# A change to a kernel

A Trainium2 kernel in raw Bass. Each change is traced through the code before it is run; then its result is given, and at the end why.

## The inputs

From the reference program:

~~~python
kernel_name = 'mk_adaln_d4_jaxref_r8_5e1dcc'
~~~

The reference program's inputs, by name, type and shape:

~~~text
L0_attn_hidden_states: float32 [4, 512, 256]
L0_attn_conv_w: float32 [8192, 1, 4]
L0_attn_w_qkv: float32 [256, 8192]
L0_attn_w_z: float32 [256, 4096]
L0_attn_w_b: float32 [256, 32]
L0_attn_w_a: float32 [256, 32]
L0_attn_w_out: float32 [4096, 256]
L0_attn_dt_bias: float32 [32]
L0_attn_A_log: float32 [32]
L0_attn_norm_w: float32 [128]
L0_ffn_gate_w: float32 [16, 256]
L0_ffn_w1: bfloat16 [16, 176, 256]
L0_ffn_w2: bfloat16 [16, 256, 176]
L0_ffn_w3: bfloat16 [16, 176, 256]
L0_ffn_sw1: bfloat16 [352, 256]
L0_ffn_sw2: bfloat16 [256, 352]
L0_ffn_sw3: bfloat16 [352, 256]
L0_c: float32 [4, 256]
L0_wmod: float32 [256, 1536]
L1_attn_wq: float32 [256, 3072]
L1_attn_wkv_a: float32 [256, 128]
L1_attn_kv_norm_w: float32 [64]
L1_attn_wkv_b: float32 [64, 4096]
L1_attn_wo: float32 [2048, 256]
L1_ffn_wq_gate: int32 [704, 256]
L1_ffn_s_gate: float32 [704]
L1_ffn_wq_up: int32 [704, 256]
L1_ffn_s_up: float32 [704]
L1_ffn_wq_down: int32 [256, 704]
L1_ffn_s_down: float32 [256]
L1_c: float32 [4, 256]
L1_wmod: float32 [256, 1536]
L2_attn_Wq_w: float32 [256, 256]
L2_attn_Wq_b: float32 [256]
L2_attn_Wo_w: float32 [256, 256]
L2_attn_Wo_b: float32 [256]
L2_attn_rms_w: float32 [256]
L2_ffn_select_weight: float32 [8, 256, 8]
L2_ffn_select_mean_diff: float32 [8, 256]
L2_ffn_imp_center: float32 [8]
L2_ffn_imp_slope: float32 [8]
L2_ffn_lora_update: float32 [8, 256, 8]
L2_ffn_lora_degen: float32 [8, 256, 8]
L2_ffn_bias_w: float32 [8, 256]
L2_ffn_debias_w: float32 [8, 256]
L2_c: float32 [4, 256]
L2_wmod: float32 [256, 1536]
L3_attn_Wq: float32 [256, 256]
L3_attn_Wk: float32 [256, 256]
L3_attn_Wv: float32 [256, 256]
L3_attn_Wo: float32 [256, 256]
L3_ffn_W1: float32 [1024, 256]
L3_ffn_W2: float32 [256, 1024]
L3_ffn_W3: float32 [1024, 256]
L3_c: float32 [4, 256]
L3_wmod: float32 [256, 1536]
~~~

## The kernel

This version passes the check below. Parts that the changes do not touch are left out, as marked.

~~~python
from contextlib import ExitStack
import numpy as np
import concourse.bass as bass
from concourse import mybir
ALU = mybir.AluOpType
ACT = mybir.ActivationFunctionType
AX_X = mybir.AxisListType.X
F32 = mybir.dt.float32
BF16 = mybir.dt.bfloat16
I32 = mybir.dt.int32
P = 128
NB, S, D = 4, 512, 256
LAYERS = 4
NC = S // P
# ... lines 15 to 17 left out
KH, RPH, DH = 16, 2, 128
# ... lines 19 to 26 left out
LN_N, LN_S, LN_H = 8, 8, 8
# ... lines 28 to 30 left out
def after(eng, sem, count):
    if count > 0:
        eng.wait_ge(sem, count)
def row_bc(col, n):
    return col.unsqueeze(2).to_broadcast([col.shape[0], col.shape[1], n])
def mask_bc(mask, k):
    return mask.unsqueeze(1).to_broadcast([mask.shape[0], k, mask.shape[1]])
# ... lines 38 to 43 left out
    def sb(self, name, shape, dt=F32):
        return self.ctx.enter_context(self.nc.sbuf_tensor(f"{self.name}_{name}", shape, dt))
# ... lines 46 to 62 left out
        sb = lambda n, s, dt=F32: ctx.enter_context(nc.sbuf_tensor(n, s, dt))
# ... lines 64 to 79 left out
        self.nhalf = sb("nhalf", [P, 2 * NB * NC])
        self.phalf = sb("phalf", [P, NB * NC])
        self.bank = [ctx.enter_context(nc.psum_tensor(f"bank{i}", [P, 512], F32)) for i in range(8)]
def opening(k):
    nc, d = k.nc, k.dram
    with Phase(nc, "mod") as ph:
# ... lines 86 to 91 left out
        c_in, silu, w_in = ph.sem("c_in"), ph.sem("silu"), [ph.sem(f"w_in{l}") for l in range(LAYERS)]
# ... lines 93 to 165 left out
def layernorm(k, layer, half, loads=None, fill=None):
    nc = k.nc
    NT = NB * NC
    with Phase(nc, f"ln{layer}{half}") as ph:
# ... lines 170 to 175 left out
        normed, turned, kept, gate_in = ph.sem("normed"), ph.sem("turned"), ph.sem("kept"), ph.sem("gate_in")
        with nc.Block() as block:
# ... lines 178 to 225 left out
            def _(act):
                for b in range(NB):
                    act.wait_ge(turned, NC * (b + 1))
                    for f in range(KD):
                        act.activation(k.hT[:, f, b, :], k.bank[2 * f + b % 2][:, :], ACT.Identity,
                                       bias=k.mod[:, layer, 2 * half, f, b:b + 1],
                                       scale=k.mod[:, layer, 2 * half + 1, f, b:b + 1]).then_inc(kept, 1)
# ... lines 233 to 252 left out
def delta_gates(k, gates, rates):
    nc, d = k.nc, k.dram
    H = KH * RPH
    with Phase(nc, "gates") as ph:
# ... lines 257 to 268 left out
        sig, ex_s, turned, row_s, stored = (ph.sem(n) for n in ("sig", "ex", "turned", "row", "stored"))
# ... lines 270 to 362 left out
HEADS = range(RPH)
# ... lines 364 to 373 left out
def delta_pipeline(k, ph, gates, rates):
    nc, d = k.nc, k.dram
    sb, sem = ph.sb, ph.sem
# ... lines 377 to 379 left out
    cv = sb("conv_v", [P, RPH, TAPS])
    wo = sb("wo", [P, RPH, D])
    wob = sb("wo_gated", [P, RPH, NB, D])
    nw = sb("norm_w", [P, 1])
    kq = sb("kq", [P, 2, 2, NB, S])
    vr = sb("v", [P, RPH, NB, S])
    zs = sb("zs", [P, 2, NB, RPH, DH])
    kt = sb("k_tok", [P, 2, NC - 1, NB, DH])
    cg = sb("cur_gates", [P, 2, RPH, 5, NC, NB])
    ss = sb("ss", [P, 2, 2, NC, NB])
# ... lines 390 to 396 stand in the diff
    nG = sb("nG", [P, 2, RPH, NC, NB])
# ... lines 398 to 404 stand in the diff
    ar = [sb(f"rates{j}", [P, NB * P]) for j in HEADS]
    small = lambda name: [sb(f"{name}{j}", [P, NB, HALF]) for j in HEADS]
# ... lines 407 to 413 stand in the diff
    hs = [{n: sem(f"{n}{j}") for n in names} for j in HEADS]
    bank = k.bank
    b4 = lambda i: bank[i][:, :].rearrange("p (b n) -> p b n", b=NB)
    Q_BANK, S_BANK, PJ_A, PJ_B, R_BANK = (0, 7), (1, 2), 3, 4, (5, 6)
    halves = (slice(0, HALF), slice(HALF, P))
    LO, HI = halves
    TS, CT, EYE = (3, 0, 2, 0, 2, 0), 1, 3
    MOVED = (slice(1, 4, 2), slice(0, 2), slice(1, 3), slice(0, 2))
# ... lines 422 to 435 left out
    def turned(q, n):
        return 2 * NC * max(q, 0) + n
# ... lines 438 to 459 left out
    def project(pe, q, n):
        N = count(q, n)
        if n == 0:
            after(pe, s["v_cv"], N)
            after(pe, s["vz_in"], 32 * q)
        elif n == 1:
            after(pe, s["a_sq"], 2 * NC * q)
        elif n <= V_ITEMS:
            after(pe, s["v_cv"], N - 1)
        else:
            pe.wait_ge(s["v_cv"], N)
        if n == V_ITEMS:
            after(pe, s["kq_in"], 32 * q)
        w = wvz[:, :, n // NB * DH:(n // NB + 1) * DH] if n < V_ITEMS else \
            wkq[:, :, DH:2 * DH] if n < V_ITEMS + K_ITEMS else wkq[:, :, 0:DH]
        for kk in range(KD):
            last = pe.matmul(pj_bank(n), w[:, kk, :], k.hT[:, kk, n % NB, :], start=(kk == 0), stop=(kk == KD - 1))
        last.then_inc(s["t_pj"], 1)
    def project_z(pe, q, m):
        if m == 0:
            pe.wait_ge(s["v_cv"], count(q, V_ITEMS))
        elif m == 4:
            pe.wait_ge(s["a_sq"], turned(q, NC))
        else:
            pe.wait_ge(s["a_z"], 2 * NC * q + m)
        for i in range(2):
            for kk in range(KD):
                last = pe.matmul(bank[PJ_B][:, i * D:(i + 1) * D],
                                 k.hT[:, kk, 2 * (m % 2) + i, m // 2 * P:(m // 2 + 1) * P],
                                 wvz[:, kk, RPH * DH:], start=(kk == 0), stop=(kk == KD - 1))
        last.then_inc(s["t_zp"], 1)
    def turn_kq(pe, q, n):
        if n == 0:
            after(pe, s["a_z"], 2 * NC * q + 4)
            pe.wait_ge(s["a_si"], count(q, V_ITEMS + K_ITEMS))
        if n == NC:
            after(pe, s["a_z"], 2 * NC * q + 8)
            pe.wait_ge(s["a_si"], count(q, ITEMS))
        after(pe, s["a_sq"], turned(q, n) if n % NC or q < 0 else 0)
        f = key if n < NC else query
        each_turned(pe, PJ_B, lambda b: f((q + 1) % 2, n % NC, b)).then_inc(s["t_kq"], 1)
# ... lines 501 to 507 left out
        par, c = next_par(t), next_chunk(t)
# ... lines 509 to 511 left out
        par, c = next_par(t), next_chunk(t)
# ... lines 513 to 585 left out
        par, c = rec_par(t), rec_chunk(t)
# ... lines 587 to 599 left out
        par, c = rec_par(t), rec_chunk(t)
        pe.wait_ge(hs[j]["a_zs"], t + 1)
        each(pe, R_BANK[j], lambda b: query(par, c, b), lambda b: St[j][:, b, :]).then_inc(hs[j]["t_qs"], 1)
    def pu(pe, t, j):
# ... lines 604 to 608 left out
        each(pe, R_BANK[j], lambda b: pto[j][:, b, :], lambda b: zz[j][:, b, :]).then_inc(h["t_pu"], 1)
    def ku(pe, t, j):
        h, par, c = hs[j], rec_par(t), rec_chunk(t)
# ... lines 612 to 616 left out
        each(pe, R_BANK[j], lambda b: kt[:, par, c, b, :], lambda b: x0[j][:, b, :]).then_inc(h["t_ku"], 1)
    def y_turn(pe, t, j, more=True):
        h = hs[j]
        pe.wait_ge(h["p_y2"], t + 1)
        if more:
            pe.wait_ge(s["a_qk"] if j else s["v_kk"], t + 1)
        each_turned(pe, R_BANK[j], lambda b: yy[j][:, b, :]).then_inc(h["t_yt"], 1)
    def w_out(pe, t, j):
        c = rec_chunk(t)
        for i in HEADS: pe.wait_ge(hs[i]["a_yt"], t + 1)
        if c == 0:
            pe.wait_ge(s["p_wb"], t // NC + 1)
        for b in range(NB):
            last = pe.matmul(bank[R_BANK[b // 2]][:, (b % 2) * D:(b % 2 + 1) * D], ww[j][:, b, :],
                             wob[:, j, b, :], start=(j == 0 and b % 2 == 0), stop=(j == RPH - 1 and b % 2 == 1),
                             skip_group_check=True)
        if j == RPH - 1:
            last.then_inc(s["t_wo"], 1)
    def tensor_stage(pe, t):
        q, a = t // NC, t % NC
        old = rec_chunk(t) > 0
        flip(pe, t)
# ... lines 639 to 645 stand in the diff
        if old:
            for j in HEADS: ks(pe, t, j)
# ... lines 648 to 661 stand in the diff
            for j in HEADS: qs(pe, t, j)
# ... lines 663 to 669 stand in the diff
        if a == 0: project(pe, q, 4)
        if a == 1:
            project_z(pe, q, 2)
            project(pe, q, 10)
# ... lines 674 to 701 stand in the diff
        N = count(q, n)
        act.wait_ge(s["t_pj"], N + 1)
        if n % NB == 0 and n < V_ITEMS:
            act.wait_ge(hs[n // NB]["t_vt"], NC * q + 1)
        if n == V_ITEMS and q >= 0:
            for j in HEADS: act.wait_ge(hs[j]["t_ks"], carried(NC * q))
        if n == V_ITEMS + K_ITEMS and q >= 0:
            for j in HEADS: act.wait_ge(hs[j]["t_qs"], carried(NC * q))
        act.activation(raw(q, n), pj_bank(n), ACT.Copy, scale=taps(n)[:, TAPS - 1:TAPS]).then_inc(s["a_pj"], 1)
    def silu(act, q, n):
        N = count(q, n)
        act.wait_ge(s["v_cv"], N + 1)
        act.activation(raw(q, n), raw(q, n), ACT.Silu).then_inc(s["a_si"], 1)
    def silu_z(act, q, m):
        act.wait_ge(s["t_zp"], 2 * NC * q + m + 1)
# ... lines 717 to 731 stand in the diff
        if c == 0:
            after(act, s["p_vec"], t // NC)
        after(act, h["t_z"], t)
        after(act, h["v_x0"], carried(t - 1))
        for b in range(NB):
            last = act.activation(vs[j][:, b, :], bank[R_BANK[j]][:, b * P:(b + 1) * P], ACT.Copy,
                                  scale=vsc[:, par, c, b:b + 1])
# ... lines 739 to 762 left out
    def corner_copy(act, t, j):
        act.wait_ge(s["t_u12"], t + 1)
        act.activation(ttb[j][LO, :, HI], pow_bank(j)[halves[j], :, :], ACT.Copy).then_inc(hs[j]["a_u12"], 1)
    def qk_copy(act, t):
        act.wait_ge(s["t_qk"], order(t) + 1)
# ... lines 768 to 776 stand in the diff
        h = hs[j]
# ... lines 778 to 805 stand in the diff
        if a == 0:
            silu(act, q, 0)
            tap(act, q, 2)
        if a == 1: silu_z(act, q, 1)
# ... lines 810 to 816 stand in the diff
            silu(act, q, 1)
            tap(act, q, 3)
        if a == 1:
            silu(act, q, 8)
            tap(act, q, 9)
# ... lines 822 to 828 stand in the diff
            silu(act, q, 2)
            tap(act, q, 4)
        if a == 1:
            silu(act, q, 9)
            silu_z(act, q, 2)
            tap(act, q, 10)
        if a == 2:
# ... lines 836 to 872 stand in the diff
        for i in range(1, TAPS):
            if i > 1:
                dve.wait_ge(s["v_cs"], 2 * N + i - 1)
            y = raw(q, n)[:, i:S]
            dve.scalar_tensor_tensor(y, pj_bank(n)[:, 0:S - i], taps(n)[:, TAPS - 1 - i:TAPS - i], y,
                                     ALU.mult, ALU.add).then_inc(s["v_cs" if i < TAPS - 1 else "v_cv"], 1)
# ... lines 879 to 885 stand in the diff
        dve.tensor_scalar(sse[:, par, 0, :, :], ss[:, par, 0, :, :], 1.0e-6, None, ALU.add).then_inc(s["v_sse"], 1)
        dve.wait_ge(s["v_sse"], 2 * n + 1)
        dve.reciprocal(rec[:, par, 0, :, :], sse[:, par, 0, :, :]).then_inc(s["v_vec"], 1)
        dve.wait_ge(s["v_vec"], 7 * n + 1)
        dve.wait_ge(s["p_cg"], n + 1)
        for j in HEADS:
            dve.tensor_tensor(R[:, par, j, :, :], cg[:, par, j, 1, :, :], rec[:, par, 0, :, :], ALU.mult).then_inc(s["v_vec"], 1)
            dve.tensor_scalar(nG[:, par, j, :, :], cg[:, par, j, 2, :, :], -1.0, None, ALU.mult).then_inc(s["v_vec"], 1)
        dve.wait_ge(s["v_vec"], 7 * n + 5)
        for j in HEADS:
            dve.tensor_tensor(RU[:, par, j, :, :], R[:, par, j, :, :], cg[:, par, j, 3, :, :], ALU.mult).then_inc(s["v_vec"], 1)
    def query_vectors(dve, q):
        par, n = (q + 1) % 2, max(q, 0)
# ... lines 899 to 907 stand in the diff
    def kk_mask(dve, t):
        dve.wait_ge(s["t_kk"], order(t) + 1)
        for j in HEADS: after(dve, hs[j]["p_nt"], t + 1)
        dve.tensor_tensor(kkm[:, :, :], b4(R_BANK[0]), mask_bc(k.neglt[:, :], NB), ALU.mult).then_inc(s["v_kk"], 1)
    def decay(dve, t, j):
        h = hs[j]
        dve.wait_ge(h["ar_in"], 16 * (order(t) + 1))
        dve.wait_ge(h["p_in"], order(t) + 1)
        after(dve, h["p_nt"], t + 1)
        after(dve, h["p_pt"], t + 1)
        dve.tensor_tensor_scan(et[j][:, :, :].rearrange("p b n -> p (b n)"), ar[j][:, :],
                               inj[j][:, :, :].rearrange("p b n -> p (b n)"), 0.0, ALU.mult, ALU.add)\
            .then_inc(h["v_et"], 1)
    def start_power(dve, t, j):
        h = hs[j]
        dve.wait_ge(h["v_et"], order(t) + 1)
        dve.wait_ge(s["v_kk"], order(t) + 1)
# ... lines 925 to 933 left out
        old, new, add = turn[j][:, TS[i], :, :], turn[j][:, TS[i + 1], :, :], turn_bank(j)[:, :, T_AT[i], :]
# ... lines 935 to 944 left out
        h, par, c = hs[j], rec_par(t), rec_chunk(t)
# ... lines 946 to 952 left out
        h, par, c = hs[j], rec_par(t), rec_chunk(t)
# ... lines 954 to 957 left out
        h, par, c = hs[j], rec_par(t), rec_chunk(t)
# ... lines 959 to 961 left out
    def output(dve, t, j):
# ... lines 963 to 974 left out
        else:
            after(dve, h["t_yt"], t)
            dve.tensor_tensor(yy[j][:, :, :], b4(R_BANK[j]), z, ALU.mult).then_inc(h["v_y"], 1)
    def state(dve, t, j):
        h, c = hs[j], rec_chunk(t)
        dve.wait_ge(h["t_ku"], open_chunks(t))
        if c:
            dve.wait_ge(h["p_sd"], inner_chunks(t))
            dve.tensor_tensor(St[j][:, :, :], St[j][:, :, :], b4(R_BANK[j]), ALU.add).then_inc(h["v_s"], 1)
        else:
            after(dve, h["t_qs"], carried(t))
            dve.tensor_copy(St[j][:, :, :], b4(R_BANK[j])).then_inc(h["v_s"], 1)
    def collect(dve, t):
        c = rec_chunk(t)
        dve.wait_ge(s["t_wo"], t + 1)
# ... lines 990 to 992 left out
        last.then_inc(s["v_acc"], 1)
    def vector_stage(dve, t):
# ... lines 995 to 998 left out
        if a == 2: convolve(dve, q, 12)
# ... lines 1000 to 1002 left out
        if a == 0: convolve(dve, q, 1)
        if a == 1: convolve(dve, q, 8)
        if a == 2: convolve(dve, q, 13)
        for j in HEADS: grow(dve, t, 1, j)
        if a == 0: convolve(dve, q, 2)
        if a:
# ... lines 1009 to 1047 stand in the diff
        pool.tensor_copy(cg[:, par, :, :, :, :].rearrange("p j i c b -> p (j i c b)"),
                         gates[:, bass.ds(RPH * kh, RPH), :, :, :].rearrange("p j i c b -> p (j i c b)"))\
            .then_inc(s["p_cg"], 1)
    def injected(pool, t, j):
        after(pool, hs[j]["v_et"], t)
        if next_chunk(t) == 0:
            pool.wait_ge(s["v_vec"], 7 * (max(t // NC, 0) + 1))
        pool.tensor_tensor(inj[j][:, :, :], mask_bc(k.ident[:, :], NB), row_bc(R[:, next_par(t), j, next_chunk(t), :], P),
                           ALU.mult).then_inc(hs[j]["p_in"], 1)
    def off_diagonal(pool, t, j):
# ... lines 1058 to 1063 left out
        pool.tensor_tensor(off[j][halves[j], :, :], kkm[LO, :, HI], et[j][LO, :, HI], ALU.mult).then_inc(h["p_nt"], 1)
    def scores(pool, t, j):
# ... lines 1066 to 1069 left out
        pool.tensor_tensor(pto[j][:, :, :], qkm[:, :, :], et[j][:, :, :], ALU.mult).then_inc(h["p_pt"], 1)
    def faded(pool, t, j):
        h, par, c = hs[j], rec_par(t), rec_chunk(t)
        after(pool, h["v_s"], open_chunks(t - 1))
        pool.wait_ge(h["t_qs"], carried(t))
        pool.tensor_tensor(St[j][:, :, :], St[j][:, :, :], row_bc(cg[:, par, j, 4, c, :], P), ALU.mult)\
            .then_inc(h["p_sd"], 1)
    def rms(pool, t):
# ... lines 1078 to 1111 stand in the diff
        for j in HEADS:
            last = pool.tensor_tensor(wob[:, j, :, :], mask_bc(wo[:, j, :], NB), k.gate[:, 0, :, :], ALU.mult)
        last.then_inc(s["p_wb"], 1)
    def pool_stage(pool, t, kh):
# ... lines 1116 to 1122 left out
        pool.wait_ge(hs[1]["p_nt"], t + 1)
        if inner:
            for j in HEADS: faded(pool, t, j)
# ... lines 1126 to 1133 stand in the diff
            sp.dma_start(wkq[:, :, :], d["L0_wkq"][0]).then_inc(s["kq_in"], 16)
            sp.dma_start(ckq[:, :, :], d["L0_ckq"][0]).then_inc(s["kq_in"], 16)
            sp.dma_start(wvz[:, :, :], d["L0_wvz"][0]).then_inc(s["vz_in"], 16)
# ... lines 1137 to 1143 left out
            sp.wait_ge(s["v_cv"], K_ITEMS + Q_ITEMS)
# ... lines 1145 to 1159 left out
        def _(act):
# ... lines 1161 to 1164 left out
            act.wait_ge(s["init_s"], len(zeroed))
# ... lines 1166 to 1169 left out
        def _(dve):
            for n in range(V_ITEMS, ITEMS):
                convolve(dve, -1, n)
            for n in range(2 * NC):
                norms(dve, -1, n)
            dve.wait_ge(s["init_s"], len(zeroed))
            key_vectors(dve, -1)
            query_vectors(dve, -1)
            for j in HEADS: decay(dve, -1, j)
            kk_mask(dve, -1)
            for j in HEADS: start_power(dve, -1, j)
        @block.gpsimd
        def _(pool):
            for v in zeroed:
                pool.memset(v[tuple([slice(None)] * len(v.shape))], 0.0).then_inc(s["init_s"], 1)
            pool.memset(kq[:, 1, :, :, S - P:], 0.0)
            pool.memset(gates[:, KH * RPH:, :, :, :], 0.0)
            pool.wait_ge(s["init_s"], len(zeroed))
# ... lines 1188 to 1194 stand in the diff
            @block.sync
            def _(sp):
                for t in range(STAGES):
# ... lines 1198 to 1207 left out
                    if a == 2:
                        sp.wait_ge(s["t_pj"], count(q, ITEMS))
                        sp.wait_ge(s["v_cv"], count(q, ITEMS))
# ... lines 1211 to 1268 left out
        sl = ph.sb("silu", [P, 2, S])
# ... lines 1270 to 1273 left out
        bank = k.bank
# ... lines 1275 to 1329 left out
        sl = ph.sb("silu", [P, 2, S])
# ... lines 1331 to 1338 left out
        bank = k.bank
# ... lines 1340 to 1412 left out
def experts(k):
# ... lines 1414 to 1416 left out
    with Phase(nc, "moe") as ph:
# ... lines 1418 to 1420 left out
        hs = ph.sb("h_split", [P, 3, KD, NB, S], BF16)
        shT = ph.sb("sharesT", [P, NB, S], BF16)
        with Phase(nc, "route") as p2:
# ... lines 1424 to 1435 left out
            st, shr, turned, kept = (p2.sem(n) for n in ("st", "shr", "turned", "kept"))
# ... lines 1437 to 1568 left out
def hadamard_mlp(k):
    nc, d = k.nc, k.dram
    with Phase(nc, "hmlp") as ph:
        w = ph.sb("w", [P, KD, 2, HID3])
        dw = ph.sb("dw", [P, NH3, D])
        with Phase(nc, "fwht") as p2:
            va = p2.sb("va", [P, KD, HID3])
            vb = p2.sb("vb", [P, KD, HID3])
            w2_in, up_in, stage, turned, kept = (p2.sem(n) for n in ("w2_in", "up_in", "stage", "turned", "kept"))
# ... lines 1578 to 1582 left out
            with nc.Block() as block:
# ... lines 1584 to 1608 left out
                def _(act):
                    for i in range(NH3 // 2):
                        act.wait_ge(turned, i + 1)
                        act.activation(dw[:, 2 * i:2 * i + 2, :].rearrange("p m n -> p (m n)"), k.bank[i][:, :], ACT.Copy,
                                       scale=HID3 ** -0.5).then_inc(kept, 1)
            p2.clear()
        gated_mlp(k, "hmlp_run", NH3, float_up(k, w), dw)
def attend(k, tag, heads, group, qT, kT, values, oT, blocks=None):
    nc = k.nc
    with Phase(nc, tag) as ph:
# ... lines 1619 to 1626 left out
        rl = ph.sb("rec", [P, 2, NC])
        scored, maxed, expd, scaled = (ph.sem(n) for n in ("scored", "maxed", "expd", "scaled"))
        turned, kept, summed, out = (ph.sem(n) for n in ("turned", "kept", "summed", "out"))
        bmax, bsum, rec, share = (ph.sem(n) for n in ("bmax", "bsum", "rec", "share"))
# ... lines 1631 to 1633 left out
        bank = k.bank
# ... lines 1635 to 1640 left out
        with nc.Block() as block:
# ... lines 1642 to 1683 left out
            def _(dve):
# ... lines 1685 to 1715 left out
                def scale(h, t):
# ... lines 1717 to 1747 left out
            def _(act):
                def exponent(h, t):
# ... lines 1750 to 1756 left out
                    act.activation(row(h, t), bank[t][:, 0:keys(t)], ACT.Exp, bias=mx[:, h % 2, t:t + 1],
                                   accum_out=l[:, h % 2, t:t + 1]).then_inc(expd, 1)
# ... lines 1759 to 1803 left out
def latent_attention(k):
    nc, d = k.nc, k.dram
    HG = 2
    with Phase(nc, "mla") as ph:
# ... lines 1808 to 1861 left out
        ss = ph.sb("ss", [P, 3, NC])
# ... lines 1863 to 1875 left out
        with nc.Fori(0, NB) as b:
            with Phase(nc, "mla_prep") as p2:
                names = "ht kv raw sq sse rs nrm nw rot rots lat kt ktt vps qa qx qn qs qc qd".split()
                s = {n: p2.sem(n) for n in names}
                with nc.Block() as block:
# ... lines 1881 to 1924 left out
                    def _(pool):
# ... lines 1926 to 1928 left out
                        x0, x1 = raw[:, :, RANK:RANK + DR // 2], raw[:, :, RANK + DR // 2:P]
# ... lines 1930 to 1944 left out
                        dve.tensor_scalar(ss[:, 1, :], ss[:, 0, :], 1.0 / RANK, 1.0e-6, ALU.mult, ALU.add).then_inc(s["sse"], 1)
# ... lines 1946 to 1978 left out
def rotary_prep(k, w, keys, values):
    nc, d = k.nc, k.dram
    G = P // DK2
    with Phase(nc, "rot_prep") as ph:
        htok = ph.sb("htok", [P, 2, NC, D])
# ... lines 1984 to 1987 left out
        ss = ph.sb("ss", [P, 3, NB, NC])
# ... lines 1989 to 1991 left out
        tk, tok, sq, sse, rs = (ph.sem(n) for n in ("tk", "tok", "sq", "sse", "rs"))
# ... lines 1993 to 1995 left out
        bank = k.bank
# ... lines 1997 to 2109 left out
def rotary_attend(k, w, keys, values):
    nc = k.nc
    with Phase(nc, "rot_att") as ph:
# ... lines 2113 to 2116 left out
        rec = ph.sb("rec", [P, 2, NC, HPG])
# ... lines 2118 to 2120 left out
        scored, maxed, turned, shifted = (ph.sem(n) for n in ("scored", "maxed", "turned", "shifted"))
# ... lines 2122 to 2125 left out
        bank = k.bank
# ... lines 2127 to 2152 left out
        with nc.Block() as block:
            @block.tensor
            def _(pe):
# ... lines 2156 to 2220 left out
                def project(b):
                    pe.wait_ge(kept, KD * (b + 1))
                    for i in range(2):
                        u = ("out", b, i)
                        ring_free(pe, u)
                        for t in (2 * i, 2 * i + 1):
                            for kk in range(KD):
                                last = pe.matmul(ring(u)[:, (t % 2) * D:(t % 2 + 1) * D], oT[:, kk, t * P:(t + 1) * P],
                                                 w["wo"][:, kk, :], start=(kk == 0), stop=(kk == KD - 1))
                        last.then_inc(projected, 1)
# ... lines 2231 to 2295 left out
            def _(act):
                def exponent(G, n):
# ... lines 2298 to 2301 left out
                    act.activation(e[:, G % 2 * HPG + i, at:at + width], ring(("exp", G, st, i))[:, 0:width], ACT.Exp,
                                   scale=DK2 ** -0.5).then_inc(expd, 1)
# ... lines 2304 to 2362 left out
        bank = k.bank
# ... lines 2364 to 2402 left out
def block_attend(k, w, keys, queries, values):
# ... lines 2404 to 2406 left out
    with Phase(nc, "blk_att") as ph:
# ... lines 2408 to 2413 left out
        scored, maxed, turned, shifted = (ph.sem(n) for n in ("scored", "maxed", "turned", "shifted"))
# ... lines 2415 to 2418 left out
        bank = k.bank
# ... lines 2420 to 2452 left out
        with nc.Block() as block:
            @block.tensor
            def _(pe):
# ... lines 2456 to 2516 left out
                def project(b):
                    pe.wait_ge(shaped, HPG * (b + 1))
                    for i in range(2):
                        u = ("out", b, i)
                        ring_free(pe, u)
                        for t in (2 * i, 2 * i + 1):
                            for g in range(HPG):
                                last = pe.matmul(ring(u)[:, (t % 2) * D:(t % 2 + 1) * D], oT[:, b % 2, g, t * P:(t + 1) * P],
                                                 w["wo"][:, g, :], start=(g == 0), stop=(g == HPG - 1))
                        last.then_inc(projected, 1)
# ... lines 2527 to 2545 left out
            def _(dve):
# ... lines 2547 to 2568 left out
                def shape(G):
# ... lines 2570 to 2631 left out
def block_attention(k):
    nc, d = k.nc, k.dram
    with Phase(nc, "blk") as ph:
# ... lines 2635 to 2640 left out
        with Phase(nc, "blk_in") as p2:
            for n, s in (("wkq", [P, KD, 2 * HPG, P]), ("wv", [P, KD, D]), ("own", [P, S])):
                w[n] = p2.sb(n, s)
            def loads(sp):
                for n, src in (("wkq", "L3_wkq"), ("wv", "L3_wv"), ("own", "block_own"), ("seen", "block_seen"),
                               ("wo", "L3_wo"), ("blocks", "block_sums"), ("lift", "block_lift")):
                    sp.dma_start(w[n][tuple([slice(None)] * len(w[n].shape))], d[src]).then_inc(loaded, 16)
# ... lines 2648 to 2656 left out
def low_rank_update(k):
    nc, d = k.nc, k.dram
    N, R = LN_N, LN_N * LN_S
    with Phase(nc, "lora") as ph:
        wu = ph.sb("wu", [P, KD, P])
        md = ph.sb("md", [P, KD, 2 * N])
        shared = ph.sb("shared", [P, KD, P])
        mb = ph.sb("mean", [P, N, D])
# ... lines 2665 to 2671 stand in the diff
        sq = ph.sb("sq", [P, NC, R])
        sc = ph.sb("score", [P, NC, N])
        gt = ph.sb("gate", [P, NC, N])
        m8 = ph.sb("max8", [P, NC, 8])
        key = ph.sb("key", [P, NC, 8])
        mr = ph.sb("marked", [P, NC, N])
# ... lines 2678 to 2682 left out
        def loads(sp):
            for dst, src in ((wu, "L2_wu"), (md, "L2_md"), (dg, "L2_degen")):
                sp.dma_start(dst[tuple([slice(None)] * len(dst.shape))], d[src]).then_inc(loaded, 16)
# ... lines 2686 to 2690 left out
        with nc.Block() as block:
            @block.vector
            def _(dve):
# ... lines 2694 to 2697 left out
                for kk in range(KD):
                    dve.tensor_tensor(shared[:, kk, :].rearrange("p (n s) -> p n s", s=LN_S),
                                      wu[:, kk, :].rearrange("p (n s) -> p n s", s=LN_S), row_bc(md[:, kk, :], LN_S), ALU.mult).then_inc(made, 1)
        ph.clear()
        names = "tk tok pr df nn ssq sco st sig top keys mark pick bt btc out tmp fin".split()
        with Phase(nc, "lora_run") as p2:
            s = {n: p2.sem(n) for n in names}
            pr_bank = [k.bank[i][:, :].rearrange("p (t n) -> p t n", t=NC) for i in (2, 6)]
            with nc.Block() as block:
# ... lines 2707 to 2741 left out
                        if b + 2 < NB:
                            tokens(b + 2)
                            projected(b + 2)
# ... lines 2745 to 2754 stand in the diff
                        after(act, s["sco"], 2 * b)
                        act.activation(sq[:, :, :], pr_bank[b % 2][:, :, 0:R], ACT.Square).then_inc(s["ssq"], 1)
                    def distances(b, t):
                        act.wait_ge(s["df"], NC * b + t + 1)
                        after(act, s["nn"], NC * b + t)
                        for n in range(N):
                            last = act.activation(junk[:, n, :], diff[:, t % 2, n, :], ACT.Square,
                                                  accum_out=nd[:, b % 2, 0, t, n:n + 1])
# ... lines 2763 to 2783 left out
                    act.activation(bT[:, :, :].rearrange("p t n -> p (t n)"), k.bank[3][:, :], ACT.Copy).then_inc(s["btc"], 1)
                @block.vector
                def _(dve):
# ... lines 2787 to 2793 stand in the diff
                        after(dve, s["sig"], b)
                        dve.tensor_reduce(sc[:, :, :], sq[:, :, :].rearrange("p t (n s) -> p t n s", s=LN_S), AX_X, ALU.add)\
                            .then_inc(s["sco"], 1)
                        dve.wait_ge(s["nn"], NC * (b + 1))
                        dve.reciprocal(nd[:, b % 2, 1, :, :], nd[:, b % 2, 0, :, :]).then_inc(s["sco"], 1)
# ... lines 2799 to 2801 left out
                        dve.tensor_tensor(sc[:, :, :], sc[:, :, :], mask_bc(sl[:, 1, :], NC), ALU.subtract).then_inc(s["st"], 1)
                        dve.wait_ge(s["st"], 4 * b + 2)
                        dve.tensor_tensor(sc[:, :, :], sc[:, :, :], mask_bc(sl[:, 0, :], NC), ALU.mult).then_inc(s["st"], 2)
                    def choose(b):
# ... lines 2806 to 2816 left out
                        dve.tensor_scalar(bb[:, :, R:R + N], mr[:, :, :], -2.0, None, ALU.is_equal).then_inc(s["pick"], 1)
                        dve.wait_ge(s["pick"], 2 * b + 1)
                        for t in range(NC):
                            last = dve.tensor_tensor(bb[:, t, 0:R].rearrange("p (n s) -> p n s", s=LN_S),
                                                     pr_bank[b % 2][:, t, R:P].rearrange("p (n s) -> p n s", s=LN_S),
                                                     row_bc(bb[:, t, R:R + N], LN_S),
                                                     ALU.mult)
                        last.then_inc(s["pick"], 1)
# ... lines 2825 to 2838 stand in the diff
                    for t in range(NC): spread(0, t)
                    for b in range(NB):
# ... lines 2841 to 2849 left out
                    dve.wait_ge(s["fin"], 6 * NB)
# ... lines 2851 to 2872 left out
def constants(bf16):
# ... lines 2874 to 2895 left out
    scale = f32((DN + DR) ** -0.5)
# ... lines 2897 to 2910 left out
def layout(x):
# ... lines 2912 to 2921 left out
    split = lambda a, n: a.reshape(KD, P, KH, n * DH)
# ... lines 2923 to 2998 left out
~~~

## The check

Each version is built for the chip and then run in the instruction-level simulator with its race detector on. The run must end, and the outputs must be finite and agree with the reference within bounds. A version can fail by a data race, a semaphore race, a deadlock, NaN or inf, wrong values, a read of memory that it has not written, or a refusal by the build. The simulator fills memory that was never written with NaN and refuses most reads of bytes that still belong to an earlier tile. The race detector takes semaphore waits and drains, with what follows from them, as order. Queue order serves between TensorE's matmuls and transposes, except in the row-tile case below; on another engine it does not order a compute instruction's write after an earlier compute instruction's read, whatever the distance. It also counts as data races, when nothing orders them, two engines on one PSUM bank and 32-partition quadrant, reads included; two matmuls from different row tiles of one tiling mode into one bank and quadrant; and two Pool instructions in which different Q7 cores both read or both write the same 16 partitions, the cores being counted from each operand's start partition. A wait on an engine's compute instruction covers its earlier compute instructions. Most reads of SBUF or PSUM bytes last written under another tensor's name are refused, padding included.

## Change 1, to the kernel above

~~~diff
--- before.py
+++ after.py
@@ -390,7 +390,6 @@
     sse = sb("sse", [P, 2, 2, NC, NB])
     rec = sb("rec", [P, 2, 2, NC, NB])
     vsc = sb("vscale", [P, 2, NC, NB])
-    fh = sb("fh", [P, 2, NC, NB])
     f2 = sb("f2", [P, 2, NC, NB])
     R = sb("R", [P, 2, RPH, NC, NB])
     RU = sb("RU", [P, 2, RPH, NC, NB])
@@ -398,7 +397,7 @@
     kkm = sb("kkm", [P, NB, P])
     qkm = sb("qkm", [P, NB, P])
     ms = sb("ms", [P, RPH, NB])
-    rho = sb("rho", [P, 3, RPH, NB])
+    rho = sb("rho", [P, 2, RPH, NB])
     per = lambda name: [sb(f"{name}{j}", [P, NB, P]) for j in HEADS]
     inj, et, vs, ttb = per("inj"), per("et"), per("vs"), per("ttb")
     pto, x0, zz, ww, yy, St = per("pto"), per("x0"), per("zz"), per("ww"), per("yy"), per("S")
@@ -407,7 +406,7 @@
     c0, c_odd, c_even, off = small("c0"), small("c_odd"), small("c_even"), small("off")
     turn = [sb(f"turned{j}", [P, 4, NB, HALF]) for j in HEADS]
     names = """vz_in kq_in wo_in init_s t_pj t_zp t_kq t_c t_q t_inv t_t11 t_xs t_u12 t_kk t_qk t_wo a_pj a_si a_z a_sq
-        a_qk v_cs v_cv v_ss v_sse v_vec v_q v_wo v_kk v_acc p_cg p_vec p_fs p_fh p_wb p_r p_rho""".split()
+        a_qk v_cs v_cv v_ss v_sse v_vec v_q v_wo v_kk v_acc p_cg p_vec p_wb p_r p_rho""".split()
     s = {n: sem(n) for n in names}
     names = """ar_in t_flip t_vt t_ks t_z t_qs t_pu t_ku t_yt a_ct a_c a_inv a_t11 a_xs a_u12 a_vs a_zs a_ms a_yt
         v_et v_u v_t v_w v_t0 v_x0 v_u2 v_qs v_o v_y v_s p_y2 p_in p_nt p_pt p_sd""".split()
@@ -639,7 +638,7 @@
         if a == 0: project(pe, q, 0)
         if a == 1: project_z(pe, q, 0)
         if a == 2: project(pe, q, 12)
-        if a == 3: project_z(pe, q, 6)
+        if a == 3: project_z(pe, q, 5)
         for j in HEADS: v_turn(pe, t, j)
         next_power(pe, t, 0)
         next_turned(pe, t, 0)
@@ -648,14 +647,14 @@
         if a == 0: project(pe, q, 1)
         if a == 1: project(pe, q, 8)
         if a == 2: project(pe, q, 13)
-        if a == 3: project_z(pe, q, 7)
+        if a == 3: project_z(pe, q, 6)
         next_power(pe, t, 1)
         next_turned(pe, t, 1)
         for j in HEADS: z_prod(pe, t, j)
         if a == 0: project(pe, q, 2)
         if a == 1: project_z(pe, q, 1)
         if a == 2: turn_kq(pe, q, 0)
-        if a == 3: turn_kq(pe, q, 4)
+        if a == 3: project_z(pe, q, 7)
         next_power(pe, t, 2)
         next_turned(pe, t, 2)
         if old:
@@ -663,7 +662,7 @@
         if a == 0: project(pe, q, 3)
         if a == 1: project(pe, q, 9)
         if a == 2: project(pe, q, 14)
-        if a == 3: turn_kq(pe, q, 5)
+        if a == 3: turn_kq(pe, q, 4)
         next_power(pe, t, 3)
         next_turned(pe, t, 3)
         for j in HEADS: pu(pe, t, j)
@@ -674,28 +673,26 @@
         if a == 2:
             turn_kq(pe, q, 1)
             project(pe, q, 15)
-        if a == 3: turn_kq(pe, q, 6)
+        if a == 3: turn_kq(pe, q, 5)
         next_power(pe, t, 4)
         next_turned(pe, t, 4)
         if a:
             for j in HEADS: ku(pe, t, j)
-        if a == 0:
-            project(pe, q, 5)
-            project(pe, q, 6)
+        if a == 0: project(pe, q, 5)
         if a == 1: project_z(pe, q, 3)
-        if a == 2:
-            turn_kq(pe, q, 2)
-            turn_kq(pe, q, 3)
-        if a == 3: turn_kq(pe, q, 7)
+        if a == 2: turn_kq(pe, q, 2)
+        if a == 3: turn_kq(pe, q, 6)
         inverse(pe, t)
         kk_prod(pe, t)
         qk_prod(pe, t)
+        if a == 0: project(pe, q, 6)
         if a == 1: project(pe, q, 11)
-        if a == 2: project_z(pe, q, 4)
+        if a == 2: turn_kq(pe, q, 3)
+        if a == 3: turn_kq(pe, q, 7)
         corner_left(pe, t)
         for j in HEADS: y_turn(pe, t, j)
         if a == 0: project(pe, q, 7)
-        if a == 2: project_z(pe, q, 5)
+        if a == 2: project_z(pe, q, 4)
         corner(pe, t)
         for j in HEADS: w_out(pe, t, j)
     def tap(act, q, n):
@@ -717,15 +714,20 @@
         for j in HEADS: after(act, hs[j]["v_y"], NC * q + m // 2)
         out = zs[:, m // 2 % 2, 2 * (m % 2):2 * (m % 2) + 2, :, :].rearrange("p b j n -> p (b j n)")
         act.activation(out, bank[PJ_B][:, :], ACT.Silu).then_inc(s["a_z"], 1)
+    def sq_to(n):
+        return (zz if n % NC > 1 else ww)[n % 2][:, :, :]
     def squares(act, q, n):
         par, N = (q + 1) % 2, turned(q, n)
         act.wait_ge(s["t_kq"], N + 1)
         if n < NC - 1:
             act.activation(kt[:, par, n, :, :], b4(PJ_B), ACT.Copy)
         if q >= 0:
-            act.wait_ge(s["t_wo"], NC * q + (2 if n < NC else 3))
-        after(act, s["v_ss"], N - 1)
-        act.activation(ww[n % 2][:, :, :], b4(PJ_B), ACT.Square).then_inc(s["a_sq"], 1)
+            if n % NC < 2:
+                act.wait_ge(s["t_wo"], NC * q + (2 if n < NC else 3))
+            else:
+                act.wait_ge(hs[n % 2]["a_ms"], NC * q + (3 if n < NC else 4))
+        after(act, s["v_ss"], N - 3)
+        act.activation(sq_to(n), b4(PJ_B), ACT.Square).then_inc(s["a_sq"], 1)
     def v_scaled(act, t, j):
         h, par, c = hs[j], rec_par(t), rec_chunk(t)
         act.wait_ge(h["t_vt"], t + 1)
@@ -768,9 +770,11 @@
         for j in HEADS: after(act, hs[j]["p_pt"], t + 1)
         act.activation(qkm[:, :, :], b4(R_BANK[1]), ACT.Copy).then_inc(s["a_qk"], 1)
     def z_copy(act, t, j):
-        h = hs[j]
+        h, q, a = hs[j], t // NC, t % NC
         act.wait_ge(h["t_z"], t + 1)
         after(act, h["t_pu"], t)
+        if a == 0: after(act, s["v_ss"], 2 * NC * q)
+        if a == 3: act.wait_ge(s["v_ss"], turned(q, NC))
         after(act, h["v_u2"], open_chunks(t - 1))
         act.activation(zz[j][:, :, :], b4(R_BANK[j]), ACT.Copy).then_inc(h["a_zs"], 1)
     def mean_sq(act, t, j):
@@ -778,28 +782,29 @@
         act.wait_ge(h["v_y"], t + 1)
         after(act, s["p_rho"], t)
         for b in range(NB):
-            last = act.activation(zz[j][:, b, :], yy[j][:, b, :], ACT.Square, accum_out=ms[:, j, b:b + 1])
+            last = act.activation(zz[j][:, b, :], yy[j][:, b, :], ACT.Square, scale=DH ** -0.5,
+                                  accum_out=ms[:, j, b:b + 1])
         last.then_inc(h["a_ms"], 1)
     def y_copy(act, t, j):
         q, a = t // NC, t % NC
         act.wait_ge(hs[j]["t_yt"], t + 1)
         if a > 1:
-            act.wait_ge(s["v_ss"], turned(q, NC if a == 2 else 2 * NC))
+            act.wait_ge(s["v_ss"], turned(q, 2 if a == 2 else NC + 2))
         act.activation(ww[j][:, :, :], b4(R_BANK[j]), ACT.Copy).then_inc(hs[j]["a_yt"], 1)
     def scalar_stage(act, t):
         q, a = t // NC, t % NC
         for j in HEADS: turned_start(act, t, j)
+        if a == 0: tap(act, q, 0)
+        if a == 2: tap(act, q, 12)
         for j in HEADS: v_scaled(act, t, j)
-        if a == 0: tap(act, q, 0)
         if a == 1: silu_z(act, q, 0)
-        if a == 2: tap(act, q, 12)
-        if a == 3: silu_z(act, q, 6)
+        if a == 3: silu_z(act, q, 5)
         for j in HEADS: keep_power(act, t, 0, j)
         for j in HEADS: keep_turned(act, t, 0, j)
         if a == 0: tap(act, q, 1)
         if a == 1: tap(act, q, 8)
         if a == 2: tap(act, q, 13)
-        if a == 3: silu_z(act, q, 7)
+        if a == 3: silu_z(act, q, 6)
         for j in HEADS: keep_power(act, t, 1, j)
         for j in HEADS: keep_turned(act, t, 1, j)
         for j in HEADS: z_copy(act, t, j)
@@ -810,7 +815,7 @@
         if a == 2:
             silu(act, q, 12)
             squares(act, q, 0)
-        if a == 3: squares(act, q, 4)
+        if a == 3: silu_z(act, q, 7)
         for j in HEADS: keep_power(act, t, 2, j)
         for j in HEADS: keep_turned(act, t, 2, j)
         if a == 0:
@@ -822,7 +827,7 @@
         if a == 2:
             silu(act, q, 13)
             tap(act, q, 14)
-        if a == 3: squares(act, q, 5)
+        if a == 3: squares(act, q, 4)
         for j in HEADS: keep_power(act, t, 3, j)
         for j in HEADS: keep_turned(act, t, 3, j)
         if a == 0:
@@ -836,37 +841,36 @@
             silu(act, q, 14)
             squares(act, q, 1)
             tap(act, q, 15)
-        if a == 3: squares(act, q, 6)
+        if a == 3: squares(act, q, 5)
         for j in HEADS: mean_sq(act, t, j)
         if a == 0:
             silu(act, q, 3)
             tap(act, q, 5)
             silu(act, q, 4)
-            tap(act, q, 6)
         if a == 1:
             silu(act, q, 10)
             silu_z(act, q, 3)
-        if a == 2:
-            squares(act, q, 2)
-            squares(act, q, 3)
-        if a == 3: squares(act, q, 7)
+        if a == 2: squares(act, q, 2)
+        if a == 3: squares(act, q, 6)
         for j in HEADS: first_block(act, t, j)
         for j in HEADS: diagonal(act, t, j)
         qk_copy(act, t)
+        if a == 0: tap(act, q, 6)
         if a == 1: tap(act, q, 11)
-        if a == 2: silu_z(act, q, 4)
+        if a == 2: squares(act, q, 3)
+        if a == 3: squares(act, q, 7)
         for j in HEADS: left_copy(act, t, j)
         for j in HEADS: y_copy(act, t, j)
         if a == 0:
             silu(act, q, 5)
+            tap(act, q, 7)
+        if a == 2: silu_z(act, q, 4)
+        for j in HEADS: corner_copy(act, t, j)
+        if a == 0:
             silu(act, q, 6)
-            tap(act, q, 7)
+            silu(act, q, 7)
         if a == 1: silu(act, q, 11)
-        if a == 2:
-            silu_z(act, q, 5)
-            silu(act, q, 15)
-        for j in HEADS: corner_copy(act, t, j)
-        if a == 0: silu(act, q, 7)
+        if a == 2: silu(act, q, 15)
     def convolve(dve, q, n):
         N = count(q, n)
         dve.wait_ge(s["a_pj"], N + 1)
@@ -879,7 +883,7 @@
     def norms(dve, q, n):
         N = turned(q, n)
         dve.wait_ge(s["a_sq"], N + 1)
-        dve.tensor_reduce(ss[:, (q + 1) % 2, n // NC, n % NC, :], ww[n % 2][:, :, :], AX_X, ALU.add).then_inc(s["v_ss"], 1)
+        dve.tensor_reduce(ss[:, (q + 1) % 2, n // NC, n % NC, :], sq_to(n), AX_X, ALU.add).then_inc(s["v_ss"], 1)
     def key_vectors(dve, q):
         par, n = (q + 1) % 2, max(q, 0)
         dve.wait_ge(s["v_ss"], turned(q, NC))
@@ -899,9 +903,7 @@
         dve.wait_ge(s["v_ss"], turned(q, 2 * NC))
         dve.tensor_scalar(sse[:, par, 1, :, :], ss[:, par, 1, :, :], 1.0e-6, None, ALU.add).then_inc(s["v_sse"], 1)
         dve.wait_ge(s["v_sse"], 2 * n + 2)
-        dve.reciprocal(rec[:, par, 1, :, :], sse[:, par, 1, :, :]).then_inc(s["v_q"], 1)
-        dve.wait_ge(s["v_q"], 2 * n + 1)
-        dve.tensor_scalar(f2[:, par, :, :], rec[:, par, 1, :, :], 1.0 / (DH * DH), None, ALU.mult).then_inc(s["v_q"], 1)
+        dve.tensor_scalar(f2[:, par, :, :], sse[:, par, 1, :, :], 1.0e-6 * DH, None, ALU.mult).then_inc(s["v_q"], 1)
     def scaled_out(dve, q):
         dve.wait_ge(s["wo_in"], 16 * (q + 1))
         dve.tensor_scalar(wo[:, :, :], wo[:, :, :], nw[:, 0:1], None, ALU.mult).then_inc(s["v_wo"], 1)
@@ -1009,39 +1011,40 @@
             for j in HEADS: update(dve, t, j)
         for j in HEADS: grow(dve, t, 2, j)
         if a == 2: norms(dve, q, 0)
-        if a == 3: norms(dve, q, 4)
         if old:
             for j in HEADS: q_state(dve, t, j)
         if a == 0: convolve(dve, q, 3)
         if a == 1: convolve(dve, q, 9)
         if a == 2: convolve(dve, q, 14)
-        if a == 3: norms(dve, q, 5)
+        if a == 3: norms(dve, q, 4)
         for j in HEADS: grow(dve, t, 3, j)
         for j in HEADS: output(dve, t, j)
-        if a == 2: norms(dve, q, 1)
-        if a == 3: norms(dve, q, 6)
         for j in HEADS: last_factor(dve, t, j)
         for j in HEADS: grow(dve, t, 4, j)
         if a == 0: convolve(dve, q, 4)
         if a == 1: convolve(dve, q, 10)
-        if a == 2: convolve(dve, q, 15)
         if a:
             for j in HEADS: state(dve, t, j)
-        if a == 2:
-            norms(dve, q, 2)
-            norms(dve, q, 3)
-            key_vectors(dve, q)
-        if a == 3:
-            norms(dve, q, 7)
-            query_vectors(dve, q)
+        decay(dve, t, 0)
+        kk_mask(dve, t)
         if a == 0: convolve(dve, q, 5)
-        for j in HEADS: decay(dve, t, j)
-        kk_mask(dve, t)
+        if a == 2: norms(dve, q, 1)
+        if a == 3: norms(dve, q, 5)
+        decay(dve, t, 1)
         for j in HEADS: start_power(dve, t, j)
         if a == 0:
             convolve(dve, q, 6)
             convolve(dve, q, 7)
         if a == 1: convolve(dve, q, 11)
+        if a == 2:
+            norms(dve, q, 2)
+            norms(dve, q, 3)
+            key_vectors(dve, q)
+            convolve(dve, q, 15)
+        if a == 3:
+            norms(dve, q, 6)
+            norms(dve, q, 7)
+            query_vectors(dve, q)
         collect(dve, t)
     def next_gates(pool, q, kh):
         par = (q + 1) % 2
@@ -1078,34 +1081,21 @@
         par, c = rec_par(t), rec_chunk(t)
         for j in HEADS: pool.wait_ge(hs[j]["a_ms"], t + 1)
         if c == 0:
-            after(pool, s["v_q"], 2 * (t // NC))
-            after(pool, s["p_fh"], t // NC)
-        pool.tensor_tensor(rho[:, 0, :, :], ms[:, :, :], mask_bc(f2[:, par, c, :], RPH), ALU.mult).then_inc(s["p_r"], 1)
-        pool.wait_ge(s["p_r"], 3 * t + 1)
-        pool.tensor_scalar(rho[:, 0, :, :], rho[:, 0, :, :], 1.0e-6, None, ALU.add).then_inc(s["p_r"], 1)
-        pool.wait_ge(s["p_r"], 3 * t + 2)
+            after(pool, s["v_q"], t // NC)
+        pool.tensor_tensor(rho[:, 0, :, :], ms[:, :, :], mask_bc(f2[:, par, c, :], RPH), ALU.add).then_inc(s["p_r"], 1)
+        pool.wait_ge(s["p_r"], t + 1)
         pool.tensor_tensor(rho[:, 1, :, :].rearrange("p j b -> p (j b)"), rho[:, 0, :, :].rearrange("p j b -> p (j b)"),
-                           k.nhalf[:, 0:RPH * NB], ALU.pow).then_inc(s["p_r"], 1)
-        pool.wait_ge(s["p_r"], 3 * t + 3)
-        pool.tensor_tensor(rho[:, 2, :, :], rho[:, 1, :, :], mask_bc(fh[:, par, c, :], RPH), ALU.mult).then_inc(s["p_rho"], 1)
+                           k.nhalf[:, 0:RPH * NB], ALU.pow).then_inc(s["p_rho"], 1)
     fl = lambda v: v.rearrange("p c b -> p (c b)")
     def normed(pool, t, j):
         h = hs[j]
         pool.wait_ge(s["p_rho"], t + 1)
         pool.wait_ge(h["a_ms"], t + 1)
-        pool.tensor_tensor(yy[j][:, :, :], yy[j][:, :, :], row_bc(rho[:, 2, j, :], P), ALU.mult).then_inc(h["p_y2"], 1)
+        pool.tensor_tensor(yy[j][:, :, :], yy[j][:, :, :], row_bc(rho[:, 1, j, :], P), ALU.mult).then_inc(h["p_y2"], 1)
     def value_scale(pool, q):
         par, n = (q + 1) % 2, max(q, 0)
         pool.wait_ge(s["v_sse"], 2 * n + 1)
         pool.tensor_tensor(fl(vsc[:, par, :, :]), fl(sse[:, par, 0, :, :]), k.phalf[:, :], ALU.pow).then_inc(s["p_vec"], 1)
-    def query_scale(pool, q):
-        par, n = (q + 1) % 2, max(q, 0)
-        pool.wait_ge(s["v_sse"], 2 * n + 2)
-        pool.tensor_tensor(fl(fh[:, par, :, :]), fl(sse[:, par, 1, :, :]), k.nhalf[:, 0:NB * NC], ALU.pow)\
-            .then_inc(s["p_fs"], 1)
-        pool.wait_ge(s["p_fs"], n + 1)
-        pool.tensor_scalar(fl(fh[:, par, :, :]), fl(fh[:, par, :, :]), DH ** -0.5, None, ALU.mult)\
-            .then_inc(s["p_fh"], 1)
     def gated_out(pool, q):
         pool.wait_ge(s["v_wo"], q + 1)
         pool.wait_ge(s["t_wo"], NC * q + 1)
@@ -1126,8 +1116,7 @@
         for j in HEADS: scores(pool, t, j)
         rms(pool, t)
         for j in HEADS: normed(pool, t, j)
-        if a == 3: query_scale(pool, q)
-    zeroed = (*ttb, *pto, *x0, *zz, *ww, *yy, *vs, *St, *et, zs, wob, vsc, fh, f2, nG, cg, rec, vr)
+    zeroed = (*ttb, *pto, *x0, *zz, *ww, *yy, *vs, *St, *et, zs, wob, vsc, f2, nG, cg, rec, vr)
     with nc.Block() as block:
         @block.sync
         def _(sp):
@@ -1188,7 +1177,6 @@
             next_gates(pool, -1, 0)
             for j in HEADS: injected(pool, -1, j)
             value_scale(pool, -1)
-            query_scale(pool, -1)
     ph.clear()
     with nc.Fori(0, KH - ROUND + 1, ROUND) as kh:
         with nc.Block() as block:
@@ -2665,7 +2653,7 @@
         dg = ph.sb("degen", [P, D])
         sl = ph.sb("slope_center", [P, 2, N])
         neg = ph.sb("neg", [P, P])
-        htok = ph.sb("htok", [P, 2, NC, D])
+        htok = ph.sb("htok", [P, 3, NC, D])
         diff = ph.sb("diff", [P, 2, N, D])
         junk = ph.sb("junk", [P, N, D])
         nd = ph.sb("norm", [P, 2, 2, NC, N])
@@ -2745,10 +2733,10 @@
                 @block.scalar
                 def _(act):
                     def copies(b):
-                        after(act, s["fin"], 6 * (b - 1))
+                        after(act, s["fin"], 6 * (b - 2))
                         for i in range(2):
                             act.wait_ge(s["tk"], 2 * b + i + 1)
-                            act.activation(htok[:, b % 2, 2 * i:2 * i + 2, :].rearrange("p t d -> p (t d)"), k.bank[i][:, :], ACT.Copy)\
+                            act.activation(htok[:, b % 3, 2 * i:2 * i + 2, :].rearrange("p t d -> p (t d)"), k.bank[i][:, :], ACT.Copy)\
                                 .then_inc(s["tok"], 1)
                     def squared(b):
                         act.wait_ge(s["pr"], b + 1)
@@ -2787,7 +2775,7 @@
                     def spread(b, t):
                         dve.wait_ge(s["tok"], 2 * b + t // 2 + 1)
                         after(dve, s["nn"], NC * b + t - 1)
-                        dve.tensor_tensor(diff[:, t % 2, :, :], mask_bc(htok[:, b % 2, t, :], N), mb[:, :, :], ALU.subtract)\
+                        dve.tensor_tensor(diff[:, t % 2, :, :], mask_bc(htok[:, b % 3, t, :], N), mb[:, :, :], ALU.subtract)\
                             .then_inc(s["df"], 1)
                     def score(b):
                         dve.wait_ge(s["ssq"], b + 1)
@@ -2825,14 +2813,14 @@
                     def weighted(b):
                         dve.wait_ge(s["out"], b + 1)
                         for i in range(2):
-                            dve.scalar_tensor_tensor(y[:, 2 * i:2 * i + 2, :], htok[:, b % 2, 2 * i:2 * i + 2, :], -1.0,
+                            dve.scalar_tensor_tensor(y[:, 2 * i:2 * i + 2, :], htok[:, b % 3, 2 * i:2 * i + 2, :], -1.0,
                                                      k.bank[4 + i][:, :].rearrange("p (t d) -> p t d", t=2), ALU.mult, ALU.add)\
                                 .then_inc(s["fin"], 1)
                         dve.wait_ge(s["fin"], 6 * b + 2)
                         dve.tensor_tensor(y[:, :, :], y[:, :, :], row_bc(m8[:, :, 0], D), ALU.mult).then_inc(s["fin"], 1)
                     def added(b):
                         dve.wait_ge(s["fin"], 6 * b + 3)
-                        dve.tensor_tensor(y[:, :, :], y[:, :, :], htok[:, b % 2, :, :], ALU.add).then_inc(s["fin"], 1)
+                        dve.tensor_tensor(y[:, :, :], y[:, :, :], htok[:, b % 3, :, :], ALU.add).then_inc(s["fin"], 1)
                         dve.wait_ge(s["fin"], 6 * b + 4)
                         add_gated(dve, k, 1, b, [y[:, 2 * i:2 * i + 2, :].rearrange("p t d -> p (t d)") for i in range(2)],
                                   tmp, s["tmp"], s["fin"], 2 * b)
~~~

### Trace

Step 1. Hunks in order.
- `fh` is dropped; `rho` shrinks from 3 planes to 2; semaphores `p_fs`, `p_fh` go.
- PE: `project_z` 5, 6, 7 and `turn_kq` 3 to 7 move later, `project` 6 moves after `qk_prod`, `project_z` 4 moves to after `y_turn`. Banks PJ_A, PJ_B.
- `sq_to(n)`: squares go to `ww` for n%4 in {0,1}, to `zz` for {2,3}; new waits on `a_ms` and `v_ss` N-3.
- `z_copy` gains `v_ss` waits; `mean_sq` gains `scale=DH ** -0.5`; `y_copy` waits for fewer norms.
- ScalarE and VectorE stage orders follow.
- `query_vectors`: reciprocal gone, `f2` is now `sse * 1e-6 * DH`, one `v_q` per call.
- `rms`: `rho0 = ms + f2`, `rho1 = rho0 ** -0.5`; `normed` reads plane 1; `query_scale` is removed; `zeroed` loses `fh`.
- Low-rank phase: `htok` gets 3 slots, index `b % 3`, `fin` wait 6*(b-2).

Step 2. Squares into `ww` and `zz`. N = 8q+n. `after(act, s["v_ss"], N - 3)` means norms up to n-4 are done, and the previous square in the same buffer is exactly n-4. For n=4 the wait is 8q+1, so norm 0 has read `ww[0]`; for n=6 it is 8q+3, so norm 2 has read `zz[0]`; for n=0 of the next q it is 8q+5, so norm 4 is done. Closed by that line.

Step 3. Does a square land on live `zz` data? Square 2 at t=4q+2 waits `a_ms[0] >= 4q+3`, which is `mean_sq` of that same t, whose scratch write to `zz` already had to follow the readers of `zz`. Squares 6 and 7 wait 4q+4, t=4q+3. The next overwrite is `z_copy`: at a=3 it waits `turned(q, NC)` = 8q+4 (norms 2, 3 done), at a=0 it waits 8q (norms 6, 7 of the previous q). Both tenancies are fenced.

Step 4. `y_copy` overwrites `ww`: at a=2 it waits 8q+2, norms 0 and 1; at a=3 8q+6, norms 4 and 5. Can this deadlock, since norm 1 now sits behind `kk_mask` on VectorE? `kk_mask` needs `t_kk`; PE reaches `kk_prod` after `turn_kq(2)`, which needs `a_sq` 8q+2, that is square 1. Square 1 waits `t_wo >= 4q+2` (previous stage) and `v_ss >= 8q-2` only. No cycle appears. For a=3, `turn_kq(6)` needs square 5, likewise ahead of `mean_sq`. Square 3 follows `qk_copy`, and `turn_kq(3)` follows `qk_prod`, so those agree. `project_z(4)` waits `a_sq` 8q+4, square 3, issued earlier on ScalarE than `silu_z(4)`.

Step 5. Projections at a=0: `project(6)` waits `v_cv` N-1, convolution 4, which VectorE issues before `decay`. `project(7)` needs convolution 5, now behind `kk_mask`; `kk_prod` precedes `project(7)` on PE. `tap(6)` follows `qk_copy` and `tap(7)` follows `silu(5)`; `silu(6)` and `silu(7)` follow `corner_copy`. The orders are compatible. `project_z` 5, 6, 7 form a chain through `a_z`, and `turn_kq(4)` waits 8q+8, issued after `silu_z(7)`.

Step 6. Algebra of the RMS. The old factor was `(ms/(sse*DH^2) + 1e-6)^-0.5 * (sse*DH)^-0.5`. Multiplying out gives `(ms/DH + 1e-6*DH*sse)^-0.5`. The new `ms` carries 1/DH because the scale is squared, and the new `f2` is `1e-6*DH*sse`. For real `sse` (at least 1e-6) the two are equal. `v_q` now counts 1 per q, and the wait is `t // NC`: at t=5 it is 1, written at t=3. Counts agree.

Step 7. But what does the first stage read in `f2`, before any `query_vectors` has filled that parity? `query_vectors(dve, -1)` fills `par = (q+1) % 2 = 0`. `ku` and `state` run only for `if a`, and `kt` has NC-1 chunks, so the recurrence lags: a=1,2,3 are chunks 0,1,2, and a=0 is chunk 3 of the previous head. The prologue's `pool.memset(kq[:, 1, :, :, S - P:], 0.0)` supplies exactly that fictitious chunk: parity 1, last chunk. So t=0 reads `f2[:, 1, 3, :]`, whose only writer so far is the memset loop over `zeroed`, which contains `f2`. Its value is 0.0.

Step 8. What is `ms` at t=0? The printed branch of `output` gives `yy = R_BANK * z`, with z from `zs`. `zs` is in `zeroed`; the stage code writes its slots from a=1 on. `kq` at that chunk, `St`, `pto`, `zz`, `x0` and `ww` are zeroed as well. Some lines of `output` are left out, but its printed product has z as a factor, so with z zero and finite operands `yy` is 0. `mean_sq` then squares zeros: `ms = 0`.

Step 9. `rms` at t=0, called without a condition as `rms(pool, t)`: `rho[:, 0] = ms + f2 = 0 + 0 = 0`. Next `ALU.pow` with `k.nhalf` (exponent -0.5, as its use and name show) gives 0 to the power -0.5, that is +inf. Before the change the added constant `1.0e-6` kept the base positive, giving 1000, and the multiplication with the zeroed `fh` gave 0. That guard has moved inside `f2`, where the zeroed parity makes it vanish.

Step 10. Following the inf: `normed` computes `yy * row_bc(rho[:, 1, ...])` = 0 * inf = NaN in every element. `y_turn` moves it to PSUM, `y_copy` to `ww`, and `w_out` multiplies it by `wob`. `wob` is zero here, but NaN times 0 stays NaN. `collect(dve, 0)` waits `t_wo >= 1` and then increments `v_acc`; its body is left out, yet its names indicate accumulation. Even without it, the inf is already produced on the way.

Step 11. Is another initial value given to `f2`? The prologue's Pool block is printed through the memsets of `zeroed`, `kq` and `gates`; then come `next_gates`, `injected` and `value_scale`. None of these writes `f2`. `query_vectors(0)` writes parity 1 only at t=3.

Step 12. Remaining hunks. `f2[par]` rewritten at t=4q+3 was last read at t=4q; VectorE passed `collect` of that stage, which follows `p_y2` through `t_wo`, so it is ordered. `htok`: `copies(b)` reuses the slot of b-3 and waits `fin >= 6*(b-2)`, which covers all of b-3. `init_s` uses `len(zeroed)`, so dropping `fh` stays consistent. The `htok` growth is 4 KiB per partition; the phase total cannot be formed from the printed lines.

Step 13. The synchronisation changes hold where printed. The numeric restructuring lacks a positive base for the dummy chunk at t=0, on every schedule. The forecast is inf from the power followed by NaN in the normalised output.

Verdict before the run: it produces NaN or inf (chance of passing: 5 in 100).

### Result

The version produced NaN or inf.

~~~text
NonfiniteError: dh_rho has 65536 nonfinite elements, 100%
~~~

## Trying a fix

Step 9 found it. `dh_rho` is `rho`; 65536 matches 128 x 4 x 128, the broadcast plane 1 that `normed` reads, all infinite. The zero start of `f2` sets it off, so the repair needs a positive start value there, inside the `init_s` order.

~~~diff
--- before.py
+++ after.py
@@ -1171,5 +1171,5 @@
         def _(pool):
             for v in zeroed:
-                pool.memset(v[tuple([slice(None)] * len(v.shape))], 0.0).then_inc(s["init_s"], 1)
+                pool.memset(v[tuple([slice(None)] * len(v.shape))], 1.0 if v is f2 else 0.0).then_inc(s["init_s"], 1)
             pool.memset(kq[:, 1, :, :, S - P:], 0.0)
             pool.memset(gates[:, KH * RPH:, :, :, :], 0.0)
~~~

With `f2` at 1.0 and `ms` at 0, the first power gives 1, and `normed` keeps the zero `yy` at zero. Parity 0 is still overwritten by `query_vectors(dve, -1)` after `init_s`, whose count is unchanged, and parity 1 at t=3. No space or wait is added. The remaining risk is a second fault behind the stop at t=0: the moved squares and norms, the `htok` slots, or left-out lines. Chance of passing: 88 in 100.

The patched version passed the check.

The pass bears out the start value of `f2` as the cause and shows the moved waits clean in this check; no run tested a moved hunk alone, and the patched version was not run on a chip. The patch cures the fault and gives up nothing of the change. "all infinite" is the arithmetic's word: the message says nonfinite. The zero `yy` of the forecast rests partly on left-out lines of `output`.

## Why change 1 failed

The rule is arithmetic in the code: zero to a negative power is infinite, so the base needs a positive term even on the dummy chunk. The old code added `1.0e-6` after the product, so the base there was 1e-6 and the power 1000; the zeroed `fh` then made the factor 0. On a chip the same operands would likely spoil the accumulated output; the body of `collect` is left out.

The trace in hindsight. The forecast was right. Step 9 decided it, with the slot's zero traced in step 7.

In step 4, "Square 1 waits `t_wo >= 4q+2` (previous stage) and `v_ss >= 8q-2` only" is false. `squares` also begins with `act.wait_ge(s["t_kq"], N + 1)`, so 8q+2 for square 1. That needs `turn_kq` 1, which PE issues before `turn_kq` 2, so the no-cycle finding survives.

Steps 7 and 8 rested on `rec_chunk`, `rec_par` and most of `output`, which are left out; step 10 guessed at `collect`. The patched version, which changes only the initial `f2`, settles that this zero was the cause and that the reordered waits pass the check.

To carry over. When an epsilon is moved from after a product into a precomputed buffer, check what that buffer holds on the dummy first trip, and whether a zero fill makes the base of a negative power zero.
